# A change to a kernel

A Trainium2 kernel in Tile for eight cores. Each change is traced through the code before it is run; then its result is given, and at the end why.

## The inputs

From the reference program:

~~~python
kernel_name = 'mk_prb_d1_jaxref_r8_406f87'
~~~

The reference program's inputs, by name, type and shape, before any split over the cores:

~~~text
L0_attn_x: bfloat16 [16, 512, 128]
L0_attn_Wq: bfloat16 [128, 128]
L0_attn_bq: bfloat16 [128]
L0_attn_Wk: bfloat16 [128, 128]
L0_attn_bk: bfloat16 [128]
L0_attn_Wv: bfloat16 [128, 128]
L0_attn_bv: bfloat16 [128]
L0_attn_Wo: bfloat16 [128, 128]
L0_attn_bo: bfloat16 [128]
L0_ffn_Wm: bfloat16 [128, 128]
L0_ffn_bm: bfloat16 [128]
L0_ffn_expert_emb: bfloat16 [16, 16]
L0_ffn_W1: bfloat16 [16, 16, 64]
L0_ffn_b1: bfloat16 [16, 64]
L0_ffn_W2: bfloat16 [16, 64, 16]
L0_ffn_b2: bfloat16 [16, 16]
L0_ffn_Wo: bfloat16 [128, 128]
L0_ffn_bo: bfloat16 [128]
~~~

## The kernel

This version passes the check below. Parts that the changes do not touch are left out, as marked.

~~~python
import contextlib
import numpy as np
import ml_dtypes
import concourse.bass as bass
import concourse.tile as tile
from concourse import mybir
from concourse.libnrt import (
    PhysicalAddress,
    get_dma_mask_from_physical,
    logical_to_physical_core_id,
)
dt = mybir.dt
AF = mybir.ActivationFunctionType
OP = mybir.AluOpType
AX = mybir.AxisListType
ENG = mybir.EngineType
BF, F32 = dt.bfloat16, dt.float32
NB = 2
T = 512
NT = 4
# ... lines 21 to 26 left out
def _consts():
# ... lines 28 to 44 left out
    for gq in range(2):
        for hl in range(4):
            for o in range(16):
                g[16 * (4 * gq + hl) + o, 296 + 128 * gq + 32 * hl + o] = 1
    return f, g.astype(ml_dtypes.bfloat16)
def kernel(tc, ins, outs):
    nc = tc.nc
    V, S, G, PE, SP = nc.vector, nc.scalar, nc.gpsimd, nc.tensor, nc.sync
    I = ins
# ... lines 54 to 57 left out
    ml_d = [nc.dram_tensor(f"ml_scratch{b}", [2, 2, 8, 4, T], BF) for b in range(NB)]
    mg_d = [nc.dram_tensor(f"mg_scratch{b}", [2, 2, 8, 4, T], BF) for b in range(NB)]
    t_d = [nc.dram_tensor(f"t_scratch{b}", [2, 16, 4, T], BF) for b in range(NB)]
    with contextlib.ExitStack() as st:
        const = st.enter_context(tc.sbuf_pool(name="const", bufs=1))
        work = st.enter_context(tc.sbuf_pool(name="work", bufs=1))
        psum = contextlib.ExitStack()
        ps = psum.enter_context(tc.tile_pool(name="ps", bufs=1, space=bass.MemoryType.PSUM))
        def ct(shape, d, name):
            return const.tile(shape, d, name=name)
        def wt(shape, d, name, tag=None, bufs=1):
            return work.tile(shape, d, name=name, tag=tag, bufs=bufs) if tag else work.tile(shape, d, name=name)
        def big(name):
            return ps.tile([128, 1024], F32, name=name, tag="s", bufs=3)
        def bank1(shape, d, name):
            if late:
                return late[0].tile(shape, d, name=name, tag="o", bufs=2)
            return ps.tile(shape, d, name=name, tag="m", bufs=1)
        late = []
        class Bank:
            def __init__(self):
                self.first = None
            def mm(self, o, a, b, **kw):
# ... lines 81 to 92 stand in the diff
        x = [ct([128, NT, 128], BF, f"x{b}") for b in range(NB)]
        cf = ct([128, 268], F32, "cf")
        cb = ct([128, 552], BF, "cb")
        wq, wk, wv, wm, woa, wof = (ct([128, 128], BF, n) for n in ("wq", "wk", "wv", "wm", "woa", "wof"))
        bqc, bmc, bmp, bvc = (ct([128, 1], BF, n) for n in ("bqc", "bmc", "bmp", "bvc"))
        emb = ct([128, 16], BF, "emb")
        w1c = ct([128, 2, 64], BF, "w1c")
        w2c = ct([128, 8, 16], BF, "w2c")
        b1r = ct([128, 64], BF, "b1r")
        b2r = ct([128, 16], BF, "b2r")
        borow = ct([2, 128], BF, "borow")
        SP.dma_start(out=x[0][:], in_=I["L0_attn_x"][0].rearrange("(p n) c -> p n c", n=NT))
        S.dma_start(out=cf[:], in_=cf_d[:, :])
        SP.dma_start(out=x[1][:], in_=I["L0_attn_x"][1].rearrange("(p n) c -> p n c", n=NT))
        SP.dma_start(out=wk[:], in_=I["L0_attn_Wk"][:, :])
        SP.dma_start(out=wq[:], in_=I["L0_attn_Wq"][:, :])
        SP.dma_start(out=wm[:], in_=I["L0_ffn_Wm"][:, :])
        SP.dma_start(out=cb[:], in_=cb_d[:, :])
        for gq in range(2):
            SP.dma_start(
                out=bmp[64 * gq : 64 * gq + 64, :],
                in_=I["L0_ffn_bm"][64 * gq : 64 * gq + 64].rearrange("(h d) -> d h", h=4).unsqueeze(2),
            )
        SP.dma_start(out=bmc[:], in_=I["L0_ffn_bm"][:].unsqueeze(1))
        SP.dma_start(out=wv[:], in_=I["L0_attn_Wv"][:, :])
        SP.dma_start(out=emb[:], in_=I["L0_ffn_expert_emb"][:, :].unsqueeze(0).to_broadcast([8, 16, 16]))
        bq32, bm32 = ct([128, 1], F32, "bq32"), ct([128, 1], F32, "bm32")
        eps = ct([128, 1], F32, "eps")
        ones32 = ct([128, 1], F32, "ones32")
        ones2 = ct([2, 128], BF, "ones2")
        G.dma_start(out=bqc[:], in_=I["L0_attn_bq"][:].unsqueeze(1))
        G.memset(eps[:], EPS)
        G.memset(ones32[:], 1.0)
        va = ct([128, NB, 3, 4, 16, 9], BF, "va")
        ks = [ct([128, 4, 9, 64], BF, f"ks{b}") for b in range(NB)]
# ... lines 128 to 136 left out
        def small_loads():
            G.memset(ones2[:], 1.0)
            G.dma_start(out=bvc[:], in_=I["L0_attn_bv"][:].unsqueeze(1))
            G.dma_start(out=borow[0:1, :], in_=I["L0_attn_bo"][:].unsqueeze(0))
            G.dma_start(out=borow[1:2, :], in_=I["L0_ffn_bo"][:].unsqueeze(0))
            G.memset(b2p[:], 0.0)
        SP.dma_start(out=b1r[:], in_=I["L0_ffn_b1"][:, :].unsqueeze(0).to_broadcast([8, 16, 64]))
        SP.dma_start(out=b2r[:], in_=I["L0_ffn_b2"][:, :].unsqueeze(0).to_broadcast([8, 16, 16]))
        SP.dma_start(out=w1c[:], in_=I["L0_ffn_W1"].rearrange("(eh e) d i -> (e d) eh i", eh=2))
# ... lines 146 to 150 left out
        SP.dma_start(out=woa[:], in_=I["L0_attn_Wo"][:, :])
        SP.dma_start(out=wof[:], in_=I["L0_ffn_Wo"][:, :])
        idf, hones, kmask = cf[:, 0:128], cf[:, 128:256], cf[:, 256:260]
        idb, bdm, rsel, hsel = cb[:, 0:128], cb[:, 128:256], cb[:, 256:288], cb[:, 288:296]
        xnT = [wt([128, T], BF, f"xnT{b}") for b in range(NB)]
        xnT32 = [wt([128, T], F32, f"xnT32{b}") for b in range(NB)]
        qx = [wt([128, 768], BF, f"qx{b}") for b in range(NB)]
        kc = [wt([128, T], BF, f"kc{b}") for b in range(NB)]
        km = [wt([128, 4, T], BF, f"km{b}") for b in range(NB)]
        okp = [wt([128, 1], F32, f"okp{b}") for b in range(NB)]
# ... lines 161 to 163 left out
        xp_, kp_, qp_, vp_ = {}, {}, {}, {}
        xt = wt([128, T], BF, "xt0", "cs", 2)
        S.preload_act_table_set("natural_log_exp_and_others")
        stt_ = [wt([128, NT, 6], F32, f"stt{b}") for b in range(NB)]
        def aggr(b):
            for n in range(NT):
                V.bn_aggr(out=mv[b][:, n, :], in_=stt_[b][:, n, :])
            S.activation(out=rstd[b][:], in_=mv[b][:, :, 1], func=AF.Ln, bias=eps[:])
            S.activation(out=rstd[b][:], in_=rstd[b][:], func=AF.Exp, scale=-0.5)
        def stats(b):
            for n in range(NT):
                V.bn_stats(out=stt_[b][:, n, :], in_=x[b][:, n, :])
            aggr(b)
        last_dve = [None]
        def norm(b):
            for n in range(NT):
                last_dve[0] = V.tensor_scalar(
                    out=xn[b][:, n, :], in0=x[b][:, n, :], scalar1=mv[b][:, n, 0:1], scalar2=rstd[b][:, n : n + 1],
                    op0=OP.subtract, op1=OP.mult,
                )
        def xpose(b):
            xp_[b] = bank1([128, T], F32, f"xp{b}")
            for n in range(NT):
                PE.transpose(xp_[b][:, 128 * n : 128 * n + 128], xn[b][:, n, :], idf)
        def xnt(b):
            V.tensor_copy(
                out=xnT[b][:].rearrange("c (p n) -> c n p", n=NT),
                in_=xp_[b][:].rearrange("c (n p) -> c n p", n=NT),
            )
        def xnt32(b, eng):
            (eng.copy if eng is S else eng.tensor_copy)(out=xnT32[b][:], in_=xp_[b][:])
        def first_qk():
            xp = [big("xp0_0"), big("xp0_1"), ps.tile([128, 128], F32, name="xp0_2", tag="o", bufs=1)]
            xp.append(bank1([128, 128], F32, "xp0_3"))
            qk = big("qk0")
            for n in range(NT):
                PE.transpose(xp[n][:, 0:128], xn[0][:, n, :], idf)
                S.copy(out=xt[:, 128 * n : 128 * n + 128], in_=xp[n][:, 0:128])
            for n in range(NT):
                c = slice(128 * n, 128 * n + 128)
                PE.matmul(qk[:, c], wk[:], xt[:, c], start=True, stop=True)
                PE.matmul(qk[:, T + 128 * n : T + 128 * n + 128], wq[:], xt[:, c], start=True, stop=True)
            kp_[0] = qk[:, 0:T].rearrange("c (n p) -> c p n", n=NT)
            qp_[0] = qk[:, T : 2 * T].rearrange("c (n m p) -> c m p n", n=NT, m=4)
            xp_[0] = xp
        def kproj(b):
            kp = bank1([128, T], F32, f"kp{b}")
            PE.matmul(kp[:], wk[:], xnT[b][:], start=True, stop=True)
            kp_[b] = kp[:].rearrange("c (p n) -> c p n", n=NT)
        def qproj(b):
            qp = bank1([128, T], F32, f"qp{b}")
            PE.matmul(qp[:], wq[:], xnT[b][:], start=True, stop=True)
            qp_[b] = qp[:].rearrange("c (m p n) -> c m p n", m=4, n=NT)
# ... lines 217 to 222 stand in the diff
            o4 = o.rearrange("c m (p n) -> c m p n", n=NT)
            if eng is S:
# ... lines 225 to 263 stand in the diff
                cp(out=va[:, b, 0, :, :, 0:8], in_=vv)
            else:
                cp(out=va[0:64, b, 1, 1:4, :, 0:8], in_=vv[0:64])
                cp(out=va[64:128, b, 2, 1:4, :, 0:8], in_=vv[64:128])
        OT = [wt([128, T], BF, f"OT{b}") for b in range(NB)]
        on = [wt([128, NT, 16, 8], BF, f"on{b}") for b in range(NB)]
        def scores(b, j, half):
            tl = [big(f"s{b}_{j}_{half}_{i}") for i in range(2)]
            def mm(c0, lhsT, q0, n, start=True, stop=True):
                for g in range(4):
                    r = slice(32 * g, 32 * g + 32)
                    c = 512 * (g % 2) + c0
                    PE.matmul(
                        tl[g // 2][:, c : c + n], lhsT[r], qx[b][r, q0 : q0 + n], start=start, stop=stop,
# ... lines 278 to 280 left out
            kv = ks[b][:, j].rearrange("p t k -> p (t k)")
            def edges(c0, c):
                mm(c0, kv[:, 192 * c : 192 * c + 128], 192 * (c + 1), 64, True, False)
                mm(c0, kv[:, 192 * c + 64 : 192 * c + 192], 192 * c + 64, 64, False, True)
            if half == 0:
# ... lines 286 to 296 left out
        def exps(b, j, half, tl):
            res = []
            for i in range(2):
                p = wt([128, 2, 512], BF, f"p{b}_{j}_{half}_{i}", "p", 4)
                S.activation(
                    out=p[:, :, 0 : WID[half]], in_=tl[i][:].rearrange("p (h t) -> p h t", h=2)[:, :, 0 : WID[half]], func=AF.Exp,
                    scale=SCALE,
                )
                res.append(p)
            return res
        def pv(b, j, half, ps_, o, bank):
            pairs_ = ((1, 128),) if half == 0 else ((3, 128), (2, 256), (0, 384))
            edges_ = ((0, 0), (1, 256)) if half == 0 else ((2, 0),)
            for g in range(4):
                p = ps_[g // 2][:, g % 2]
                h = 4 * g + j
                for m, c in pairs_:
                    c0 = m * 36 + g * 9
                    bank.mm(o[:, c0 : c0 + 9], p[:, c : c + 128], va[:, b, 0, m, h, :])
                for e, c in edges_:
                    c0 = 144 + g * 81 + e * 27
                    bank.mm(o[:, c0 : c0 + 27], p[:, c : c + 128], va[:, b, :, e + 1, h, :])
        def finish_group(b, j, o):
# ... lines 320 to 342 left out
        def finish_batch(b, pool):
            otp = pool.tile([128, T], BF, name=f"otp{b}", tag="o", bufs=1 if pool is ps else 2)
            for n in range(NT):
                PE.transpose(otp[:, 128 * n : 128 * n + 128], on[b][:, n].rearrange("p h d -> p (h d)"), idb)
            V.tensor_copy(out=OT[b][:], in_=otp[:])
        bd = ct([128, 8, 16], BF, "bd")
        bd2 = bd[:].rearrange("p h e -> p (h e)")
        wmT = ct([128, 128], BF, "wmT")
        wmp = ct([128, 128], BF, "wmp")
        we = ct([128, 128], F32, "we")
        trep = wt([128, NB, 8, T], BF, "trep")
        mlr, mgr = {}, {}
        wop = ct([128, 2, 128], BF, "wop")
        mb = ct([128, 2, 2, 64], BF, "mb")
        b2p = ct([128, 2, 4, 32], BF, "b2p")
        cbs = ct([128, 128], F32, "cbs")
        xr = [wt([128, NT, 128], F32, f"xr{b}", "xn", 2) for b in range(NB)]
        ohT = [wt([128, 2, T], BF, f"ohT{b}") for b in range(NB)]
        gT = [wt([128, T], BF, f"gT{b}") for b in range(NB)]
        lp_, oh_, ml_, mg_, g_ = {}, {}, {}, {}, {}
        def wmt():
            G.tensor_tensor(
                out=bd[:], in0=bdm.rearrange("p (h e) -> p h e", h=8),
                in1=emb[:].unsqueeze(1).to_broadcast([128, 8, 16]), op=OP.mult,
            )
            wtp = big("wtp")[:].bitcast(BF)[:, 0:128]
            PE.transpose(wtp, wm[:], idb)
            V.tensor_copy(out=wmT[:], in_=wtp)
        def wmperm():
            V.tensor_copy(
                out=wmp[:].rearrange("c (g d h) -> c g d h", g=2, d=16),
                in_=wm[:].rearrange("c (g h d) -> c g d h", g=2, h=4),
            )
            V.tensor_copy(out=bm32[:], in_=bmp[:])
        def wemb():
            wep = bank1([128, 128], F32, "wep")
            PE.matmul(wep[:], wmT[:], bd2, start=True, stop=True)
# ... lines 380 to 386 stand in the diff
                V.tensor_scalar(out=tT[:], in0=tp[:], scalar1=bm32[:], scalar2=None, op0=OP.add)
            SP.dma_start(out=t_d[b].ap().rearrange("g d h t -> (g d h) t"), in_=tT[:])
            for gq in range(2):
                SP.dma_start(
                    out=trep[:, b, 4 * gq : 4 * gq + 4].rearrange("p h t -> p (h t)"),
                    in_=t_d[b][gq].rearrange("d h t -> d (h t)").unsqueeze(0).to_broadcast([8, 16, 4 * T]),
                )
        NH = NT * 8
        def logits_mm(b, lp, ns=range(NT)):
            for n in ns:
                PE.matmul(lp[:, n], bmc[:].to_broadcast([128, 128]), bd2, start=True, stop=False)
                PE.matmul(lp[:, n], xnT32[b][:, 128 * n : 128 * n + 128], we[:], start=False, stop=True)
        def logits_evac(b, lp):
            L = wt([128, NH, 16], F32, f"L{b}", "L", 1)
            V.tensor_copy(out=L[:].rearrange("p a e -> p (a e)"), in_=lp.rearrange("p n c -> p (n c)"))
            lp_[b] = L[:]
        def logits(b):
            lp = bank1([128, NT, 128], F32, f"lp{b}")
            logits_mm(b, lp)
# ... lines 406 to 446 stand in the diff
                    )
# ... lines 448 to 459 stand in the diff
            V.tensor_scalar(out=ssum[:], in0=ssum[:], scalar1=1.0, scalar2=None, op0=OP.add)
# ... lines 461 to 467 stand in the diff
                for gq in range(2):
                    sl = slice(32 * gq, 32 * gq + 32)
                    G.tensor_tensor(
                        out=mg[:, :, k, sl].rearrange("p n (e h) -> p n e h", e=8),
                        in0=ml_[b][:, :, k, sl].rearrange("p n (e h) -> p n e h", e=8),
                        in1=gv[:, :, gq].unsqueeze(2).to_broadcast([128, NT, 8, 4]), op=OP.mult,
                    )
            G.tensor_tensor(out=gsum[:], in0=oh_[b][0][:], in1=bc(g1), op=OP.mult)
# ... lines 476 to 492 stand in the diff
            V.tensor_copy(out=gT[b][:], in_=tp[:, 0])
        def expert_weights():
            for v in range(2):
                for eh in range(2):
                    c0 = 260 + v * 4 + eh * 2
                    V.tensor_scalar(
# ... lines 499 to 504 stand in the diff
                    in1=hsel[:, 4 * gq : 4 * gq + 4].unsqueeze(2).to_broadcast([128, 4, 16]), op=OP.mult,
                )
            wp = bank1([128, 2, 128], F32, "wp")
            for gq in range(2):
                PE.matmul(wp[:, gq], cb[:, 296 + 128 * gq : 424 + 128 * gq], wof[:], start=True, stop=True)
            V.tensor_copy(out=wop[:], in_=wp[:])
        def residual():
            cbp = bank1([128, 128], F32, "cbp")
            PE.matmul(cbp[:], bvc[:].to_broadcast([128, 128]), woa[:], start=True, stop=False)
            PE.matmul(cbp[:], ones2[:], borow[:], start=False, stop=True)
            V.tensor_copy(out=cbs[:], in_=cbp[:])
            for b in range(NB):
# ... lines 517 to 604 stand in the diff
                    out=km[b][:, j, :], in0=kc[b][:], scalar1=kmask[:, j : j + 1], scalar2=None, op0=OP.mult
                )
            for m in range(4):
                mk = wt([128, T], F32, f"mk{b}_{m}", "L", 1)
                V.memset(mk[:], -1e30)
                V.memset(mk[0:64, max(128 * m - 64, 0) : 128 * m + 128 if m else T], 0.0)
                V.memset(mk[64:128, 128 * m : min(128 * m + 192, T)], 0.0)
                for h in range(16):
                    g = h // 4
                    r = slice(32 * g, 32 * g + 32)
                    sp = pf.tile([128, T], F32, name=f"fs{b}_{m}_{h}", tag="pre", bufs=4)
                    PE.matmul(
                        sp[:, 0:T], qx[b][r, 192 * m : 192 * m + 128], km[b][r, h % 4, :], start=True, stop=True,
                        tile_position=(32 * g, 0),
                    )
                    sm = wt([128, T], F32, f"fm{b}_{m}_{h}", "L2", 1)
                    mx = wt([128, 1], F32, f"fx{b}_{m}_{h}", "fx", 2)
                    V.tensor_tensor(out=sm[:], in0=sp[:, 0:T], in1=mk[:], op=OP.add)
                    V.tensor_reduce(out=mx[:], in_=sm[:], axis=AX.X, op=OP.max)
                    V.tensor_scalar(out=mx[:], in0=mx[:], scalar1=-SCALE, scalar2=None, op0=OP.mult)
                    pm = wt([128, T], BF, f"fp{b}_{m}_{h}", "hid", 5)
                    S.activation(out=pm[:], in_=sm[:], func=AF.Exp, scale=SCALE, bias=mx[:])
                    pt = pf.tile([128, T], BF, name=f"ft{b}_{m}_{h}", tag="pre", bufs=4)
                    for i in range(4):
                        PE.transpose(pt[:, 128 * i : 128 * i + 128], pm[:, 128 * i : 128 * i + 128], idb)
                    ptb = wt([128, T], BF, f"fb{b}_{m}_{h}", "hid", 5)
                    V.tensor_copy(out=ptb[:], in_=pt[:])
                    fo = pf.tile([128, 9], F32, name=f"fo{b}_{m}_{h}", tag="o", bufs=2)
                    for i in range(4):
                        PE.matmul(
                            fo[:], ptb[:, 128 * i : 128 * i + 128], va[:, b, 0, i, h, :], start=i == 0, stop=i == 3
                        )
                    rs = wt([128, 1], F32, f"fr{b}_{m}_{h}", "fr", 2)
                    V.reciprocal(out=rs[:], in_=fo[:, 8:9])
                    V.tensor_scalar(
                        out=on[b][:, m, h, :], in0=fo[:, 0:8], scalar1=rs[:], scalar2=None, op0=OP.mult
                    )
        units = [(b, th, k) for b in range(NB) for th in range(2) for k in range(2)]
        NU = len(units)
        Z = {}
        zbuf = [wt([128, 8, 256], BF, f"z{i}") for i in range(4)]
        def make_z(i):
            b, th, k = units[i]
            z = Z[i] = zbuf[i % 4]
            ts = slice(256 * th, 256 * th + 256)
            for gq in range(2):
                (V if i in (1, 5) else G).tensor_tensor(
                    out=z[:, 4 * gq : 4 * gq + 4], in0=mlr[b, gq, k][:, :, ts],
                    in1=trep[:, b, 4 * gq : 4 * gq + 4, ts], op=OP.mult,
                )
# ... lines 655 to 657 left out
        def mask_mm(i):
# ... lines 659 to 661 left out
            pre = PRE[i] = [pf.tile([128, 512], F32, name=f"pre{i}_{g}", tag="pre", bufs=4) for g in range(4)]
# ... lines 663 to 686 left out
        def comb_mm(i):
# ... lines 688 to 690 left out
            comb, bank = comb_[b, th]
# ... lines 692 to 702 left out
        def out_chunk(b, th):
            comb, _ = comb_[b, th]
# ... lines 705 to 708 left out
            for n in range(2):
                PE.matmul(fin[:, n], otv[:, 2 * th + n], woa[:], start=True, stop=False)
                for gq in range(2):
                    PE.matmul(
                        fin[:, n], cs[:, gq, 128 * n : 128 * n + 128], wop[:, gq], start=False, stop=gq == 1,
                    )
            sl = slice(2 * th, 2 * th + 2)
            V.tensor_tensor(out=ot[b][:, sl], in0=fin[:], in1=xr[b][:, sl], op=OP.add)
        psum.close()
        pf = st.enter_context(tc.tile_pool(name="pf", bufs=1, space=bass.MemoryType.PSUM))
        late.append(pf)
        sends = [(0, 0, 4), (1, 0, 2), (1, 2, 4)]
        with tc.collective(replica_groups=[list(range(8))], shared_outs=[every[:]], sems=len(sends)) as cc:
            def send(si):
                b, n0, n1 = sends[si]
                cols = slice(128 * n0, 128 * n1)
                ov = out[:, :, :].rearrange("(r b) (p n) c -> p b r (n c)", b=NB, n=NT)
                src = ot[b][:].rearrange("p n c -> p (n c)")[:, cols]
                for arm in tc.SwitchCoreId([ENG.Pool, ENG.SP], n=128):
# ... lines 728 to 731 left out
                    dst = phys(0)
                    if r:
                        pa = PhysicalAddress.from_phys(dst, node_id=arm.node_id_4)
                        cc.remote_dma(
                            every[:, r, b, cols], src, remote_sem=cc.sems[si],
                            pid=pa.pnc, routing_id=pa.rid, dma_engine_mask=get_dma_mask_from_physical(phys(r), dst),
                        )
                    else:
                        SP.dma_start(out=ov[:, b, 0, cols], in_=src)
                        if si == 0:
                            cc.wait_entry_barrier(synchronizes=[every[:]])
                        inc = sum(bin(get_dma_mask_from_physical(phys(q), dst)).count("1") for q in range(1, 8))
# ... lines 744 to 749 stand in the diff
                for i in range(NU):
                    if i + 1 < NU:
                        banks = mask_mm(i + 1)
                    for g in range(4):
# ... lines 754 to 768 stand in the diff
                        if k:
                            out_chunk(b, th)
                comb_mm(NU - 1)
                out_chunk(1, 1)
            for i in range(4):
                make_z(i)
            with tc.manual_schedule(engines={ENG.PE, ENG.Activation, ENG.DVE}):
                with tc.If(safe > 0, preferred_fallthrough_block=True) as guard:
                    experts()
                with guard.Else():
                    for b in range(NB):
# ... lines 780 to 783 left out
~~~

## The check

Each version is built for the chip and then run in the instruction-level simulator with its race detector on. The run must end, and the outputs must be finite and agree with the reference within bounds. A version can fail by a data race, a semaphore race, a deadlock, NaN or inf, wrong values, a read of memory that it has not written, or a refusal by the build. The simulator fills memory that was never written with NaN and refuses most reads of bytes that still belong to an earlier tile. Tile gives a tile its slot at its first write; tiles of one tag take their slots in the order in which the code first writes them, while other ready work may be reordered; a deadlock over slots is found when the kernel is built.

## Change 1, to the kernel above

~~~diff
--- before.py
+++ after.py
@@ -81,12 +81,6 @@
                 i = PE.matmul(o, a, b, start=self.first is None, stop=True, skip_group_check=True, **kw)
                 if self.first is None:
                     self.first = i
-                else:
-                    tc.add_manual_dep(
-                        i.ins, self.first.ins.name,
-                        mybir.DependencyInfo(mybir.DependencyClass.NoSync, mybir.DependencyReason.DATA),
-                        reason="bank start",
-                    )
                 return i
         pass
         pass
@@ -217,6 +211,7 @@
         ab = [wt([128, 2], F32, f"ab{b}") for b in range(NB)]
         def kevac(b):
             V.tensor_copy(out=kc[b][:].rearrange("c (p n) -> c p n", n=NT), in_=kp_[b])
+        def kred(b):
             V.tensor_reduce(out=ab[b][:, 1:2], in_=kc[b][:], axis=AX.X, op=OP.max, apply_absolute_value=True)
         def qevac(b, eng):
             o = qx[b][:].rearrange("c (m t) -> c m t", m=4)[:, :, 0:128]
@@ -225,39 +220,47 @@
                 S.activation(out=o4, in_=qp_[b], func=AF.Identity, bias=bq32[:])
             else:
                 V.tensor_scalar(out=o4, in0=qp_[b], scalar1=bq32[:], scalar2=None, op0=OP.add)
+        def qred(b):
+            o = qx[b][:].rearrange("c (m t) -> c m t", m=4)[:, :, 0:128]
             V.tensor_reduce(out=ab[b][:, 0:1], in_=o, axis=AX.XY, op=OP.max, apply_absolute_value=True)
-        def kguard_a(b):
+        def kprod(b):
             abp = wt([128, 1], F32, f"abp{b}")
             V.tensor_tensor(out=abp[:], in0=ab[b][:, 0:1], in1=ab[b][:, 1:2], op=OP.mult)
-            bnd = bank1([128, 1], F32, f"bnd{b}")
-            PE.matmul(bnd[:], hones, abp[:], start=True, stop=True)
             V.tensor_copy(
                 out=qx[b][:].rearrange("p (m c) -> p m c", m=4)[:, 0:3, 128:192],
                 in_=qx[b][:, 0:64].unsqueeze(1).to_broadcast([128, 3, 64]),
             )
+            return abp
+        def kbound(b, abp):
+            bnd = bank1([128, 1], F32, f"bnd{b}")
+            PE.matmul(bnd[:], hones, abp[:], start=True, stop=True)
             return bnd
+        def kguard_a(b):
+            return kbound(b, kprod(b))
         def kguard_b(b, bnd):
             V.tensor_scalar(out=okp[b][:], in0=bnd[:], scalar1=BOUND / SCALE, scalar2=None, op0=OP.is_le)
             kmo = wt([128, 4], F32, f"kmo{b}")
             V.tensor_scalar(out=kmo[:], in0=kmask, scalar1=okp[b][:], scalar2=None, op0=OP.mult)
             return kmo
-        def kmasked(b, kmo, j, pool=False):
-            i = V.tensor_scalar(
+        def kmasked(b, kmo, j, e1=None, e2=None):
+            e1, e2 = e1 or V, e2 or V
+            e1.tensor_scalar(
                 out=km[b][:, j, :], in0=kc[b][:], scalar1=kmo[:, j : j + 1], scalar2=None, op0=OP.mult
             )
             o = ks[b][:, j].rearrange("p (c t) k -> p c t k", c=3)[:, :, 0:3:2, :]
             kv = kc[b][:, 64:448].rearrange("p (c t k) -> p c t k", c=3, t=2)
-            if pool:
-                G.tensor_scalar(out=o, in0=kv, scalar1=kmo[:, j : j + 1], scalar2=None, op0=OP.mult)
-            else:
-                V.tensor_scalar(out=o, in0=kv, scalar1=kmo[:, j : j + 1], scalar2=None, op0=OP.mult)
-            return i
+            e2.tensor_scalar(out=o, in0=kv, scalar1=kmo[:, j : j + 1], scalar2=None, op0=OP.mult)
         def vproj(b, part, eng):
+            vevac(b, part, eng, vmm(b, part))
+        def vmm(b, part):
             n = 4 if part == 0 else 3
             vp = bank1([128, n * 128], F32, f"vp{b}_{part}")
             for i in range(n):
                 o = 128 * i + 64 * part
                 PE.matmul(vp[:, 128 * i : 128 * i + 128], xnT[b][:, o : o + 128], wv[:], start=True, stop=True)
+            return vp
+        def vevac(b, part, eng, vp):
+            n = 4 if part == 0 else 3
             vv = vp[:].rearrange("p (i h d) -> p i h d", i=n, h=16)
             cp = eng.copy if eng is S else eng.tensor_copy
             if part == 0:
@@ -380,7 +383,7 @@
             S.copy(out=we[:], in_=wep[:])
         def tproj(b, xin, eng, tp):
             PE.matmul(tp[:], wmp[:], xin, start=True, stop=True)
-            tT = wt([128, T], BF, f"tT{b}")
+            tT = wt([128, T], BF, f"tT{b}", "tT", 1) if 0 else wt([128, T], BF, f"tT{b}")
             if eng is S:
                 S.activation(out=tT[:], in_=tp[:], func=AF.Identity, bias=bm32[:])
             else:
@@ -406,41 +409,61 @@
             lp_[b] = lp[:].rearrange("p n (h e) -> p (n h) e", e=16)
         def bc(t):
             return t[:].unsqueeze(2).to_broadcast([128, NH, 16])
+        mlr_, mgr_ = (
+            [wt([128, 4, T], BF, f"{name}{i}") for i in range(n)] for name, n in (("mlr", 5), ("mgr", 8))
+        )
+        ebase = ct([128, 1], F32, "ebase")
         def top(b):
             L = lp_[b]
             m1, m2 = (wt([128, NH], F32, f"{n}{b}") for n in ("m1", "m2"))
             oh1, oh2 = (wt([128, NH, 16], BF, f"{n}{b}") for n in ("oh1", "oh2"))
             L2 = wt([128, NH, 16], F32, f"L2{b}", "L2", 1)
-            V.tensor_reduce(out=m1[:], in_=L, axis=AX.X, op=OP.max)
-            V.tensor_tensor(out=oh1[:], in0=L, in1=bc(m1), op=OP.is_equal)
-            V.scalar_tensor_tensor(
-                out=L2[:].rearrange("p a e -> p (a e)"), in0=oh1[:].rearrange("p a e -> p (a e)"), scalar=-1e30,
-                in1=L.rearrange("p a e -> p (a e)"), op0=OP.mult, op1=OP.add,
-            )
-            V.tensor_reduce(out=m2[:], in_=L2[:], axis=AX.X, op=OP.max)
-            V.tensor_tensor(out=oh2[:], in0=L2[:], in1=bc(m2), op=OP.is_equal)
             D = wt([128, NH, 16], F32, f"D{b}", "D", 1)
-            G.tensor_tensor(out=D[:], in0=L2[:], in1=bc(m1), op=OP.subtract)
-            S.activation(out=D[:], in_=D[:], func=AF.Exp)
             g2 = wt([128, NH], F32, f"g2{b}")
-            V.tensor_tensor(out=g2[:], in0=m2[:], in1=m1[:], op=OP.subtract)
-            S.activation(out=g2[:], in_=g2[:], func=AF.Exp)
-            oh_[b] = (oh1, oh2)
             ml = wt([128, NT, 2, 64], BF, f"ml{b}", "ml", 1)
-            for k, oh in enumerate((oh1, oh2)):
-                ohv = oh[:].rearrange("p (n g h) e -> p n g e h", n=NT, g=2)
+            oh_[b], ml_[b] = (oh1, oh2), ml
+            def low(k, eng):
+                ohv = oh_[b][k][:].rearrange("p (n g h) e -> p n g e h", n=NT, g=2)
                 mlv = ml[:].rearrange("p n k (g e h) -> p n k g e h", g=2, e=8)
                 for gq in range(2):
-                    V.tensor_tensor(
+                    eng.tensor_tensor(
                         out=mlv[:, :, k, gq], in0=ohv[:, :, gq, 0:8], in1=ohv[:, :, gq, 8:16], op=OP.add
                     )
-            ml_[b] = ml
-            return D, g2
-        def replicate(b, dst, d, src, name, bufs):
+            def second():
+                V.scalar_tensor_tensor(
+                    out=L2[:].rearrange("p a e -> p (a e)"), in0=oh1[:].rearrange("p a e -> p (a e)"), scalar=-1e30,
+                    in1=L.rearrange("p a e -> p (a e)"), op0=OP.mult, op1=OP.add,
+                )
+                G.tensor_tensor(out=D[:], in0=L2[:], in1=bc(m1), op=OP.subtract)
+            def exps_():
+                S.activation(out=D[:], in_=D[:], func=AF.Exp)
+                S.activation(out=g2[:], in_=g2[:], func=AF.Exp)
+            def pows():
+                G.tensor_tensor(
+                    out=g2[:], in0=ebase[:].to_broadcast([128, NH]), in1=g2[:], op=OP.pow
+                )
+                G.tensor_tensor(
+                    out=D[:].rearrange("p a e -> p (a e)"), in0=ebase[:].to_broadcast([128, NH * 16]),
+                    in1=D[:].rearrange("p a e -> p (a e)"), op=OP.pow,
+                )
+            return {
+                "m1": lambda: V.tensor_reduce(out=m1[:], in_=L, axis=AX.X, op=OP.max),
+                "oh1": lambda: V.tensor_tensor(out=oh1[:], in0=L, in1=bc(m1), op=OP.is_equal),
+                "second": second,
+                "low0": lambda: low(0, G),
+                "m2": lambda: V.tensor_reduce(out=m2[:], in_=L2[:], axis=AX.X, op=OP.max),
+                "oh2": lambda: V.tensor_tensor(out=oh2[:], in0=L2[:], in1=bc(m2), op=OP.is_equal),
+                "gap": lambda: V.tensor_tensor(out=g2[:], in0=m2[:], in1=m1[:], op=OP.subtract),
+                "low1": lambda: low(1, G),
+                "exps": exps_,
+                "pows": pows,
+                "gates": lambda: gates(b, D, g2),
+            }
+        def replicate(b, dst, d, src, bufs):
             SP.dma_start(out=d[b].ap().rearrange("k g e h t -> (k g e h) t"), in_=src)
             for k in range(2):
                 for gq in range(2):
-                    t = dst[b, gq, k] = wt([128, 4, T], BF, f"{name}{b}_{gq}_{k}", name, bufs)
+                    t = dst[b, gq, k] = bufs[(4 * b + 2 * k + gq) % len(bufs)]
                     SP.dma_start(
                         out=t[:].rearrange("p h t -> p (h t)"),
                         in_=d[b][k, gq].rearrange("e h t -> e (h t)").unsqueeze(1).to_broadcast([8, 16, 4 * T]),
@@ -448,12 +471,15 @@
         def flip(tp, src, i):
             for n in range(NT):
                 PE.transpose(tp[:, i, 128 * n : 128 * n + 128], src(n), idb)
+        fl_ = {}
+        def ml_pe(b):
+            tp = fl_["ml", b] = bank1([128, 1, T], BF, f"mlp{b}")
+            flip(tp, lambda n: ml_[b][:, n].rearrange("p k c -> p (k c)"), 0)
         def ml_flip(b):
             mlT = wt([128, T], BF, f"mlT{b}")
-            tp = bank1([128, 1, T], BF, f"mlp{b}")
-            flip(tp, lambda n: ml_[b][:, n].rearrange("p k c -> p (k c)"), 0)
+            tp = fl_["ml", b]
             V.tensor_copy(out=mlT[:], in_=tp[:, 0])
-            replicate(b, mlr, ml_d, mlT[:], "mlr", 5)
+            replicate(b, mlr, ml_d, mlT[:], mlr_)
         def gates(b, D, g2):
             ssum, g1 = (wt([128, NH], F32, f"{n}{b}") for n in ("ssum", "g1"))
             V.tensor_reduce(out=ssum[:], in_=D[:], axis=AX.X, op=OP.add)
@@ -461,7 +487,7 @@
             V.reciprocal(out=g1[:], in_=ssum[:])
             V.tensor_tensor(out=g2[:], in0=g2[:], in1=g1[:], op=OP.mult)
             mg = wt([128, NT, 2, 64], BF, f"mg{b}", "mg", 1)
-            gsum = wt([128, NH, 16], BF, f"gsum{b}", "gsum", 1)
+            gsum = wt([128, NH, 16], BF, f"gsum{b}", "L" if b else "gsum", 1)
             gt2 = wt([128, NH, 16], BF, f"gt2{b}", "gt2", 1)
             for k, g in enumerate((g1, g2)):
                 gv = g[:].rearrange("p (n g h) -> p n g h", n=NT, g=2)
@@ -476,17 +502,20 @@
             G.tensor_tensor(out=gt2[:], in0=oh_[b][1][:], in1=bc(g2), op=OP.mult)
             G.tensor_tensor(out=gsum[:], in0=gsum[:], in1=gt2[:], op=OP.add)
             mg_[b], g_[b] = mg, gsum
+        def mg_pe(b):
+            tp = fl_["mg", b] = bank1([128, 1, T], BF, f"mgp{b}")
+            flip(tp, lambda n: mg_[b][:, n].rearrange("p k c -> p (k c)"), 0)
         def mg_flip(b):
             mgT = wt([128, T], BF, f"mgT{b}")
-            tp = bank1([128, 1, T], BF, f"mgp{b}")
-            flip(tp, lambda n: mg_[b][:, n].rearrange("p k c -> p (k c)"), 0)
+            tp = fl_["mg", b]
             V.tensor_copy(out=mgT[:], in_=tp[:, 0])
-            replicate(b, mgr, mg_d, mgT[:], "mgr", 8)
-        def oh_flip(b):
-            tp = bank1([128, 2, T], BF, f"ohp{b}")
+            replicate(b, mgr, mg_d, mgT[:], mgr_)
+        def oh_pe(b):
+            tp = fl_["oh", b] = bank1([128, 2, T], BF, f"ohp{b}")
             for k in range(2):
                 flip(tp, lambda n: oh_[b][k][:, 8 * n : 8 * n + 8].rearrange("p h e -> p (h e)"), k)
-            V.tensor_copy(out=ohT[b][:], in_=tp[:])
+        def oh_flip(b):
+            V.tensor_copy(out=ohT[b][:], in_=fl_["oh", b][:])
         def g_flip(b):
             tp = bank1([128, 1, T], BF, f"gp{b}")
             flip(tp, lambda n: g_[b][:, 8 * n : 8 * n + 8].rearrange("p h e -> p (h e)"), 0)
@@ -499,6 +528,7 @@
                         out=mb[:, v, eh, :], in0=b1r[:], scalar1=cf[:, c0 : c0 + 1], scalar2=cf[:, c0 + 1 : c0 + 2],
                         op0=OP.mult, op1=OP.add,
                     )
+        def expert_out():
             for gq in range(2):
                 G.tensor_tensor(
                     out=b2p[:, gq, :, 0:16], in0=b2r[:].unsqueeze(1).to_broadcast([128, 4, 16]),
@@ -517,88 +547,123 @@
                 G.tensor_tensor(
                     out=xr[b][:], in0=x[b][:], in1=cbs[:].unsqueeze(1).to_broadcast([128, NT, 128]), op=OP.add,
                 )
-        with tc.manual_schedule(engines={ENG.PE, ENG.Activation, ENG.DVE}):
-            stats(0)
-            V.tensor_copy(out=bq32[:], in_=bqc[:])
-            norm(0)
-            first_qk()
-            for n in range(NT):
-                V.bn_stats(out=stt_[1][:, n, :], in_=x[1][:, n, :])
-            kevac(0)
-            aggr(1)
-            qevac(0, S)
-            for n in range(NT):
-                S.copy(out=xnT32[0][:, 128 * n : 128 * n + 128], in_=xp_[0][n][:, 0:128])
-            wmt()
-            wmperm()
-            wep = bank1([128, 128], F32, "wep")
-            PE.matmul(wep[:], wmT[:], bd2, start=True, stop=True)
-            S.copy(out=we[:], in_=wep[:])
-            tproj(0, xt[:], S, ps.tile([128, T], F32, name="tp0", tag="o", bufs=1))
-            bnd = kguard_a(0)
-            V.tensor_copy(
-                out=xnT[0][:].rearrange("c (p n) -> c n p", n=NT), in_=xt[:].rearrange("c (n p) -> c n p", n=NT)
-            )
-            kmo = kguard_b(0, bnd)
-            kmasked(0, kmo, 0)
-            vproj(0, 0, S)
-            cur0 = scores(0, 0, 0)
-            vproj(0, 1, V)
-            for j in range(1, 4):
-                kmasked(0, kmo, j)
-            norm(1)
-        def attend(b, cur):
-            for j in range(4):
-                p0 = exps(b, j, 0, cur)
-                cur = scores(b, j, 1)
-                o = ps.tile([128, 468], F32, name=f"o{b}_{j}", tag="o", bufs=1)
-                bank = Bank()
-                pv(b, j, 0, p0, o, bank)
-                p1 = exps(b, j, 1, cur)
-                if j < 3:
-                    cur = scores(b, j + 1, 0)
-                pv(b, j, 1, p1, o, bank)
-                finish_group(b, j, o)
-        xpose(1)
-        xnt(1)
-        xnt32(1, V)
-        kproj(1)
-        kevac(1)
-        qproj(1)
-        qevac(1, V)
-        kmo = kguard_b(1, kguard_a(1))
-        for j in range(4):
-            kmasked(1, kmo, j)
-        okn = bank1([1, 1], F32, "okn")
-        for b in range(NB):
-            PE.matmul(okn[:], okp[b][:], ones32[:], start=b == 0, stop=b == NB - 1)
+        G.memset(ebase[:], float(np.e))
+        attention_order = tc.manual_schedule(engines={ENG.PE, ENG.Activation, ENG.DVE})
+        order = contextlib.ExitStack()
+        order.enter_context(attention_order)
+        stats(0)
+        V.tensor_copy(out=bq32[:], in_=bqc[:])
+        norm(0)
+        first_qk()
+        for n in range(NT):
+            V.bn_stats(out=stt_[1][:, n, :], in_=x[1][:, n, :])
+        kevac(0)
+        kred(0)
+        aggr(1)
+        qevac(0, S)
+        qred(0)
+        for n in range(NT):
+            S.copy(out=xnT32[0][:, 128 * n : 128 * n + 128], in_=xp_[0][n][:, 0:128])
+        wmt()
+        wmperm()
+        wep = bank1([128, 128], F32, "wep")
+        PE.matmul(wep[:], wmT[:], bd2, start=True, stop=True)
+        S.copy(out=we[:], in_=wep[:])
+        tproj(0, xt[:], S, ps.tile([128, T], F32, name="tp0", tag="o", bufs=1))
+        bnd = kguard_a(0)
+        V.tensor_copy(
+            out=xnT[0][:].rearrange("c (p n) -> c n p", n=NT), in_=xt[:].rearrange("c (n p) -> c n p", n=NT)
+        )
+        kmo0 = kguard_b(0, bnd)
+        kmasked(0, kmo0, 0)
+        vproj(0, 0, S)
+        cur = scores(0, 0, 0)
+        vproj(0, 1, V)
+        kmasked(0, kmo0, 1)
+        norm(1)
+        small_loads()
+        W = {}
         flag = ct([1, 1], dt.int32, "flag")
-        V.tensor_scalar(out=flag[:], in0=okn[:], scalar1=NB * 128 - 0.5, scalar2=None, op0=OP.is_ge)
-        attend(0, cur0)
+        def put(k, f):
+            def g():
+                W[k] = f()
+            return g
+        def steps(b, *names):
+            def f():
+                for n in names:
+                    W["top", b][n]()
+            return f
+        def okflag():
+            V.tensor_scalar(
+                out=flag[:], in0=W["okn"][:], scalar1=NB * 128 - 0.5, scalar2=None, op0=OP.is_ge
+            )
+        def okcount():
+            okn = W["okn"] = bank1([1, 1], F32, "okn")
+            for b in range(NB):
+                PE.matmul(okn[:], okp[b][:], ones32[:], start=b == 0, stop=b == NB - 1)
+        def logits(b):
+            lp = bank1([128, NT, 128], F32, f"lp{b}")
+            logits_mm(b, lp)
+            lp_[b] = lp[:].rearrange("p n (h e) -> p (n h) e", e=16)
+            W["top", b] = top(b)
+        def km_(b, j, *e):
+            return lambda: kmasked(b, W["kmo", b], j, *e)
+        W["kmo", 0] = kmo0
+        pre = {
+            1: [lambda: xpose(1)],
+            2: [lambda: kproj(1)],
+            3: [lambda: qproj(1)],
+            5: [put("bnd", lambda: kbound(1, W["abp"]))],
+            6: [put("v0", lambda: vmm(1, 0))],
+            7: [put("v1", lambda: vmm(1, 1))],
+            8: [lambda: logits(0)],
+            12: [lambda: ml_pe(0)],
+            13: [lambda: oh_pe(0)],
+            14: [okcount],
+            15: [lambda: mg_pe(0)],
+        }
+        mid = {
+            0: [km_(0, 2, V, G), km_(0, 3, V, G)],
+            1: [lambda: xnt(1), lambda: xnt32(1, V)],
+            2: [lambda: kevac(1), lambda: kred(1)],
+            3: [lambda: qevac(1, V)],
+            5: [put(("kmo", 1), lambda: kguard_b(1, W["bnd"])), km_(1, 0), km_(1, 1, G, G), km_(1, 2, G, G), km_(1, 3, G, G)],
+            6: [lambda: vevac(1, 0, S, W["v0"])],
+            7: [lambda: vevac(1, 1, V, W["v1"])],
+            8: [steps(0, "m1", "oh1", "low0")],
+            9: [steps(0, "second")],
+            10: [steps(0, "oh2", "gap", "low1", "exps")],
+            12: [lambda: ml_flip(0), steps(0, "gates")],
+            13: [lambda: oh_flip(0)],
+            14: [okflag],
+            15: [lambda: mg_flip(0)],
+        }
+        end = {
+            3: [lambda: qred(1), put("abp", lambda: kprod(1))],
+            9: [steps(0, "m2")],
+            13: [expert_weights],
+        }
+        groups = [(b, j) for b in range(NB) for j in range(4)]
+        for i, (b, j) in enumerate(groups):
+            o = ps.tile([128, 468], F32, name=f"o{b}_{j}", tag="o", bufs=1)
+            bank = Bank()
+            for half in range(2):
+                h = 2 * i + half
+                p = exps(b, j, half, cur)
+                if h < 15:
+                    cur = scores(*groups[(h + 1) // 2], (h + 1) % 2)
+                for f in pre.get(h, ()):
+                    f()
+                pv(b, j, half, p, o, bank)
+                for f in mid.get(h, ()):
+                    f()
+            finish_group(b, j, o)
+            for f in end.get(2 * i + 1, ()):
+                f()
         safe = nc.values_load(
-            flag[0:1, 0:1], engines=(ENG.PE, ENG.Activation, ENG.DVE, ENG.Pool), min_val=0, max_val=1
+            flag[0:1, 0:1], engines=(ENG.PE, ENG.Activation, ENG.DVE, ENG.Pool, ENG.SP), min_val=0, max_val=1
         )
-        vproj(1, 0, S)
-        vproj(1, 1, S)
-        lp0 = bank1([128, NT, 128], F32, "lp0")
-        logits_mm(0, lp0)
-        logits_evac(0, lp0[:])
-        gate0 = top(0)
-        tproj(1, xnT[1][:].rearrange("c (p n) -> c n p", n=NT), V, bank1([128, T], F32, "tp1"))
-        ml_flip(0)
-        gates(0, *gate0)
-        mg_flip(0)
-        logits(1)
-        gate1 = top(1)
-        ml_flip(1)
-        gates(1, *gate1)
-        mg_flip(1)
-        oh_flip(0)
-        g_flip(0)
-        attend(1, scores(1, 0, 0))
-        small_loads()
-        with tc.issue_after(last_dve[0].ins):
-            expert_weights()
+        order.close()
         def safe_attention(b):
             for j in range(4):
                 V.tensor_scalar(
@@ -744,6 +809,8 @@
                         cc.wait_inc(cc.sems[si], inc, acquire=[every[:, :, b, cols]])
                         SP.dma_start(out=ov[:, b, 1:8, cols], in_=every[:, 1:8, b, cols])
             def experts():
+                logits(1)
+                steps(1, "m1", "oh1", "low0", "second", "m2", "gap", "pows")()
                 banks = mask_mm(0)
                 for g in range(4):
                     w1_mm(0, g, banks)
@@ -754,15 +821,29 @@
                         if i + 1 < NU:
                             w1_mm(i + 1, g, banks)
                         w2_mm(i, g)
-                    if i + 4 < NU:
-                        make_z(i + 4)
                     if i == 0:
+                        steps(1, "oh2", "low1")()
+                        expert_out()
+                        g_flip(0)
+                    elif i == 1:
+                        ml_pe(1)
+                        ml_flip(1)
+                        steps(1, "gates")()
+                        tproj(1, xnT[1][:].rearrange("c (p n) -> c n p", n=NT), S, bank1([128, T], F32, "tp1"))
                         finish_batch(0, pf)
                         finish_batch(1, pf)
                         residual()
-                    elif i == 1:
+                    elif i == 2:
+                        mg_pe(1)
+                        mg_flip(1)
+                        oh_pe(1)
                         oh_flip(1)
                         g_flip(1)
+                    if i + 4 < NU:
+                        if i + 4 == 5:
+                            make_z(4)
+                        if i + 4 > 4:
+                            make_z(i + 4)
                     if i:
                         comb_mm(i - 1)
                         b, th, k = units[i - 1]
~~~

### Trace

1. Diff, hunk by hunk.
 - `Bank.mm`: drops the manual dependency on `self.first`.
 - `kevac`/`kred`, `qevac`/`qred`, `kprod`/`kbound`, `vmm`/`vevac`: splits. `kmasked` takes engines e1 and e2.
 - `tproj`: an `if 0` expression on the tT tile.
 - `mlr_` (5) and `mgr_` (8) become fixed buffers; `ebase` is added; `top` returns a dict of steps, with `pows` on G.
 - `replicate` indexes `(4*b+2*k+gq) % len(bufs)`. Flips split into `*_pe` and evacuation. `gsum1` moves to tag "L". `expert_out` is split off.
 - The attention body becomes one manual schedule with pre/mid/end tables. `values_load` gains SP.
 - `experts()` gains batch 1's logits, top, gates, flips, `tproj(1)`, plus `g_flip(0)` and `expert_out`; `make_z(4)` is delayed.

2. Does the lost "bank start" edge let an accumulating matmul run before the `start=True` one? All `pv` calls now sit between `order.enter_context(attention_order)` and `order.close()`, with ENG.PE listed. `comb_mm` runs from `experts()`, inside `tc.manual_schedule(engines={ENG.PE, ...})`. PE is therefore emitted in code order, and the Trainium skill's TensorE page says matmuls start and complete in program order. The first call has `start=self.first is None` true; it clears the bank's bits, and later matmuls overwrite or add. Each o tile (468×4 = 1872 B) has its own bank under tag "o". Closed.

3. Tag "m" has one slot in `ps`; could PE block on a reader later in its own order? By h:
 - 1: `xpose(1)` is read by `xnt`/`xnt32` in mid 1. 2: kp by `kevac` in mid 2. 3: qp by `qevac` in mid 3.
 - 5: bnd by `kguard_b` in mid 5. 6 and 7: the vp tiles, in mid 6 and 7.
 - 8: lp0 by m1 and oh1 (mid 8) and `second` (mid 9).
 - 12: mlp0; 13: ohp0; 14: okn; 15: mgp0, each evacuated in the same mid.
 Nothing claims "m" at h = 9 to 11, so lp0's long life is harmless. No cycle.

4. Tag "s", three slots of two banks. xp0_0, xp0_1 and qk0 fill it; wtp takes qk0's slot after `kevac(0)` and `qevac(0, S)`, which precede `wmt()`. `scores(0,0,0)` takes the next two after their evacuations. In the loop, `exps(h)` is written before `scores(h+1)`, so two slots free before two are claimed. Tag "p" (4): two per half, and `pv(h)` precedes `exps(h+1)`. Tag "o" (1): `finish_group` precedes the next group's first `pv`. Closed.

5. Table dependencies. `km_(0,2)` and `km_(0,3)` run at mid 0, before `scores(0,2,0)` at h = 3; `kmasked(0,kmo0,1)` runs before the loop. abp is put in end[3] after `qevac(1)` at mid 3, and read in pre[5]. `W["kmo",1]` is put first in mid[5], ahead of the km_ lambdas that look it up. `scores(1,0,0)` is issued at h = 7, after km[1] and ks[1] are traced at mid 5. `vevac(1,·)` at mid 6 and 7 precedes `pv(1,0,·)` at h = 8. okp[1] at mid 5 precedes okcount at 14. Every name is set before use.

6. top(0): m1, oh1 and low0 at 8; `second` at 9; m2 at end 9; oh2, gap, low1 and exps at 10; `ml_pe` and gates at 12. `second` has one PSUM input (L), oh1 being SBUF. D on G reads L2 and m1, both SBUF, so GpSimd never touches PSUM. `gap` waits for m2, which is written before it. Order holds.

7. top(1) in `experts()`: `late` is non-empty, so lp1 goes to `pf` tag "o" and is free after `second`. `pows` computes e^(m2−m1) and e^(L2−m1). Gap is ≤ 0; the masked entry, near −1e30, gives 0, matching exp; other values are finite. `G.memset(ebase[:], float(np.e))` writes the base first. Is pow legal on Pool's tensor_tensor? The operands are fp32 SBUF, all 128 partitions; the Trainium skill does not say which ALU ops Pool accepts. It stays a residual risk.

8. mlr reuse. Batch 0 uses buffers 0..3; batch 1 uses 4, 0, 1, 2. Do batch 1's DMAs overwrite live data? Units 0..3, all batch 0, are made by `for i in range(4): make_z(i)` before the If; `ml_flip(1)` is at i = 1. The tiles are tracked, so the DMA gets the WAR wait. mgr has 8 distinct buffers. SBUF is the same 5 + 8 tiles of 4 KiB as the old tags.

9. The expert loop. `mask_mm(0)` precedes everything at i = 0; batch 0's ohT is from h = 13 and mb from end[13]. i = 0: `expert_out` and `g_flip(0)`. i = 1: `ml_pe`, `ml_flip`, gates and `tproj(1)` come before the `make_z` block, where `i + 4 == 5` makes 4 and then 5. trep batch 1 and mlr[1] are thus written first. Unit 4 is consumed by `w1_mm(4)` at i = 3; zbuf[0]'s old reader was `w1_mm(0)`. i = 2: `oh_flip(1)` precedes `mask_mm(4)` at i = 3; `mg_flip(1)` precedes unit 4's stages. i = 3 makes z 7, needed at i = 6. Last trip: no `make_z`, then `comb_mm(7)`.

10. Could gT[0], b2p or wop be read too early? wop is read in `out_chunk`, first reached at i = 2; xr and OT are written at i = 1. gT and b2p have readers in left-out lines; if those are in `comb_mm`, the first is at i = 1, after i = 0 wrote them. The printed lines do not show a reader in `w2_mm(0)`.

11. Slots in the branches. pf tag "o" (2): wp, gp0, mlp1, tp1, otp0, otp1, cbp, mgp1, ohp1 and gp1 are each written by PE and then evacuated in code order. gsum1 on "L" meets only mk tiles, which finish earlier in the Else; L21 on "L2" likewise follows fm. `"ml"`, `"mg"`, `"D"` and `"gt2"`: batch 0's readers all precede `experts()`, since `mg_pe(0)` is at h = 15. gsum0 on its own tag stays until `g_flip(0)`. No slot cycle.

12. SP now has DMAs inside the If, so it needs the branch value: `ENG.SP` is in `values_load`. The DRAM scratch write and its reads are both SP; the Trainium skill says queue order does not order them, so Tile's dependency wait must, as it already had to for the same statements. Whether the Else calls `experts()` is left out. The doubled names (m11, ssum1) share a one-slot tag, released within the first branch.

13. Weighing: no printed line shows a fault. The riskiest new access is `make_z(4)` on mlr[1]/trep[1], closed by `ml_flip(1)` and `tproj(1)` standing above it at i == 1. Remaining doubts are Pool pow and the left-out gT readers. A pass is the forecast.

Verdict before the run: it passes the check (chance of passing: 73 in 100).

### Result

The version passed the check.

## Why change 1 passed

A near version deadlocked:

~~~text
concourse.bass_interp.DeadlockException: Deadlock detected!
Tile gsum1_1430 (needed by I-1436, InstTensorTensor from kernel.py::501) is waiting for a slot of tag 'gsum' of pool 'work' (bufs=1); all of that tag's slots are held by gsum0_1061.
If the tiles on a line above must be live at the same time, raise bufs= for their tag or give some of them another tag.
Core 0, ins I-1438, InstTensorTensor from kernel.py::503 deadlocked waiting for instruction I-1436, InstTensorTensor from kernel.py::501 to complete in instruction I-1438
Core 0, ins I-1542, InstMatmult from kernel.py::473 deadlocked waiting for instruction I-1438, InstTensorTensor from kernel.py::503 to complete in instruction I-1542
[cut]
~~~

From that version to this one:

~~~diff
--- before.py
+++ after.py
@@ -488,5 +488,5 @@
             V.tensor_tensor(out=g2[:], in0=g2[:], in1=g1[:], op=OP.mult)
             mg = wt([128, NT, 2, 64], BF, f"mg{b}", "mg", 1)
-            gsum = wt([128, NH, 16], BF, f"gsum{b}", "gsum", 1)
+            gsum = wt([128, NH, 16], BF, f"gsum{b}", "L" if b else "gsum", 1)
             gt2 = wt([128, NH, 16], BF, f"gt2{b}", "gt2", 1)
             for k, g in enumerate((g1, g2)):
~~~

The easiest place to break was the one-slot tag of `gsum`. `order.close()` ends the attention order before the branch. `gsum0` is written before it by `gates(0)`, but its reader `g_flip(0)` now stands inside `experts()`, under `tc.If(safe > 0, ...)`. `gsum1` is written inside the same branch, by `steps(1, "gates")()`.

With both on tag `gsum`, the near build stopped: `gsum1_1430` waits for a slot "held by gsum0_1061". This happened although `g_flip(0)` at i == 0 precedes `gates(1)` at i == 1. Likely, a tile made outside the branch and read in it gives its slot back only after the whole If/Else; the message names the holder, not that rule. The blocked matmul named after it is likely a transpose in `flip`.

The one differing line, `"L" if b else "gsum"`, gives `gsum1` another slot. On tag `L` the only printed holders still written are the `mk` tiles, made and read in `safe_attention`, which by its name serves the Else arm, though its call is left out; the only printed call of `logits_evac`, `logits_evac(0, lp0[:])`, is gone. The tags `ml`, `mg`, `D`, `gt2` and `L2` stay safe because batch 0's readers all stand before the If. In the kernel before the change, `g_flip(0)` and both `gates` calls also stood before the If.

On a chip. No chip run of this version is shown, and a pass in the simulator leaves that open.

The trace in hindsight. The forecast was right, but step 11, which had to decide it, only half closed the risk: it put `gsum1` on "L" without seeing why. Its words "stays until `g_flip(0)`" are false. The near run shows `gsum0` still holding its slot when `gates(1)` asks at i == 1, after `g_flip(0)` at i == 0.

The other counts hold on recounting: 1872 bytes for an o tile, mlr buffers 4, 0, 1, 2, the first `out_chunk` at i == 2.

The result settles the Pool `pow` doubt of step 7 for the checker, and that no gT or b2p read in step 10 came too early. Step 9's old reader of zbuf[0], step 10's readers and step 12's Else arm rested on left-out lines.

To carry over. When a change moves the last reader of a one-slot tile into an If arm, check whether that arm also makes a new tile of the same tag: program order inside the arm need not free the slot, so give the new tile another tag whose holders end before the If or live inside its arms.
